# A change to a kernel

A Trainium2 kernel in Tile for eight cores. Each change is traced through the code before it is run; then its result is given, and at the end why.

## The inputs

From the reference program:

~~~python
kernel_name = 'mk_recurrent_d2_jaxref_r4_41cfc6'
~~~

The reference program's inputs, by name, type and shape, before any split over the cores:

~~~text
L0_attn_x: bfloat16 [4, 1024, 256]
L0_attn_qkv_w: bfloat16 [256, 768]
L0_attn_qkv_b: bfloat16 [768]
L0_attn_proj_w: bfloat16 [256, 256]
L0_attn_proj_b: bfloat16 [256]
L0_attn_rel_bias: bfloat16 [127, 16]
L0_ffn_w_router: bfloat16 [256, 32]
L0_ffn_w_gate: bfloat16 [32, 256, 256]
L0_ffn_w_up: bfloat16 [32, 256, 256]
L0_ffn_w_down: bfloat16 [32, 256, 256]
L1_attn_Wq: bfloat16 [256, 256]
L1_attn_bq: bfloat16 [256]
L1_attn_Wk: bfloat16 [256, 256]
L1_attn_bk: bfloat16 [256]
L1_attn_Wv: bfloat16 [256, 256]
L1_attn_bv: bfloat16 [256]
L1_ffn_Wg: bfloat16 [256, 8]
L1_ffn_bg: bfloat16 [8]
L1_ffn_W1: bfloat16 [8, 256, 1024]
L1_ffn_b1: bfloat16 [8, 1024]
L1_ffn_W2: bfloat16 [8, 1024, 256]
L1_ffn_b2: bfloat16 [8, 256]
~~~

## The kernel

This version passes the check below. Parts that the changes do not touch are left out, as marked.

~~~python
from contextlib import ExitStack
import numpy as np
import ml_dtypes
import concourse.bass as bass
import concourse.tile as tile
from concourse import mybir
F32 = mybir.dt.float32
BF = mybir.dt.bfloat16
U32 = mybir.dt.uint32
AF = mybir.ActivationFunctionType
OP = mybir.AluOpType
AX = mybir.AxisListType
GROUPS = [list(range(8))]
NB = 129
def input_shard_spec():
    ax = ("core_a", "core_b", "hbm")
    return {
        "L0_attn_x": (("core_a", "core_b"), "hbm", None),
        "L0_ffn_w_gate": (ax, None, None),
        "L0_ffn_w_up": (ax, None, None),
        "L0_ffn_w_down": (ax, None, None),
    }
def _consts():
    bf = ml_dtypes.bfloat16
    p = np.arange(128)
    ident = np.eye(128)
    ustrict = (p[:, None] < p[None, :]).astype(np.float64)
    uincl = (p[:, None] <= p[None, :]).astype(np.float64)
    nlow = -(p[:, None] >= p[None, :]).astype(np.float64)
    ones = np.ones((128, 128))
    seg = np.tile((np.arange(128) % 32 != 0)[None, :], (128, 1))
    iorow = np.repeat(np.arange(192)[None, :], 128, 0)
    ca = np.concatenate([ident, ones, iorow], 1).astype(bf)
    seg8 = np.tile((np.arange(64) % 8 != 0)[None, :], (128, 1))
    cb = np.concatenate([ustrict, uincl, nlow, seg, seg8], 1).astype(bf)
# ... lines 36 to 49 left out
    iota32 = np.tile(1.0 * ex, (128, 1))
    B1 = np.tile(1024.0 * e4 + 128 * core, (128, 1))
    B2 = np.tile(4096.0 + 32 * e4 - 128 - 1024 * e4, (128, 1))
    coef = np.tile(128.0 - 32 * np.arange(4), (128, 1))
    col = np.tile(np.arange(32.0), (128, 1))
    pp = p[:, None].astype(np.float64)
    mh = np.tile(np.array([-0.5] * 4 + [0.5, -1.0, 0, 0]), (128, 1))
# ... lines 57 to 59 left out
    cval = np.tile((np.arange(8) // 2)[None, :], (128, 1))
# ... lines 61 to 72 left out
    def __init__(self, tc, engine):
        self._tc, self._engine = tc, engine
    def __getattr__(self, name):
        fn = getattr(self._engine, name)
        return lambda *a, **k: self._tc.keep_in_program_order(fn(*a, **k))
def kernel(tc, ins, outs):
    nc = tc.nc
    V, S, G, PE = (_InOrder(tc, e) for e in (nc.vector, nc.scalar, nc.gpsimd, nc.tensor))
    SP = nc.sync
# ... lines 82 to 89 left out
    x2_d = nc.dram_tensor("x2_d", [4, 128, 256], BF)
    hsel_d = nc.inline_tensor(hsel_np, name="hsel")
    y_all = nc.dram_tensor("y_all", [5, 8, 128, 256], BF)
    x_all = nc.dram_tensor("x_all", [128, 8, 1024], BF)
    with (
        tc.sbuf_pool(name="sb", bufs=1) as sb,
        tc.sbuf_pool(name="wk", bufs=2) as wk,
        tc.psum_pool(name="pg", bufs=4) as pg,
        ExitStack() as l0ps,
    ):
        pb = l0ps.enter_context(tc.psum_pool(name="pb", bufs=2))
        def T(name, shape, dt=F32, tag=None):
            return sb.tile(shape, dt, name=name, tag=tag or name)
        def P1(shape=(128, 512), dt=F32):
            return pg.tile(list(shape), dt, name="pg1", tag="pg1")
        def P2(shape=(128, 1024), dt=F32):
            return pb.tile(list(shape), dt, name="pb1", tag="pb1")
        def AG(dst, src, pattern, stream, sizes=None):
            with tc.collective(replica_groups=GROUPS, shared_outs=[dst], sems=1, stream=stream) as cc:
                (recv,) = cc.sems
                inc = cc.remote_dma_broadcast_einops(dst, src, remote_sem=recv, repeat=pattern)
                cc.wait_inc(recv, inc, acquire=[dst])
# ... lines 112 to 130 left out
        rb = ins["L0_attn_rel_bias"][:, :]
        SP.dma_start(out=relT[:].rearrange("q j h -> q (j h)"), in_=bass.AP(rb.tensor, rb.offset, [[16, 64], [1, 1024]]))
        hsel = T("hsel", [16, 1024], BF)
        SP.dma_start(out=hsel[:], in_=hsel_d[:, :])
        def hold(inst, after, why):
            tc.add_manual_dep(
                inst.ins, after.ins.name, mybir.DependencyInfo(mybir.DependencyClass.Sync, mybir.DependencyReason.DATA), reason=why
            )
        wg = T("wg", [128, 4, 2, 256], BF)
# ... lines 140 to 151 left out
        b2r = T("b2r", [8, 256], BF)
        it512 = T("it512", [128, 512], mybir.dt.int16)
        W1 = T("W1", [128, 8, 2, 1024], BF)
        W2 = T("W2", [128, 8, 8, 256], BF)
        def load_l0(after, which):
            for t, n in which:
                if n in ("gate", "up", "down"):
                    i = SP.dma_start(out=t[:].rearrange("p e k f -> p (e k) f"), in_=ins["L0_ffn_w_" + n][:, :, :].rearrange("e (k p) f -> p (e k) f", p=128))
                elif n == "w":
                    i = SP.dma_start(out=t[:], in_=ins["L0_attn_proj_w"][:, :].rearrange("(k p) e -> p k e", p=128))
                else:
                    i = SP.dma_start(out=t[:], in_=ins["L0_attn_proj_b"][:].unsqueeze(0))
                hold(i, after, "behind the routing exchange")
        def load_one(chain, o, i):
            d = SP.dma_start(out=o, in_=i)
            hold(d, chain[-2], "two loads in flight")
            chain.append(d)
# ... lines 169 to 181 left out
        def load_w(after, es):
            chain = [after, after]
            ld = lambda o, i: load_one(chain, o, i)
            for e in es:
                ld(W1[:, e], ins["L1_ffn_W1"][e].rearrange("(k p) f -> p k f", p=128))
                ld(W2[:, e], ins["L1_ffn_W2"][e].rearrange("(t p) d -> p t d", p=128))
        ident, ones, iorow, io192 = ca[:, 0:128], ca[:, 128:256], ca[:, 256:384], ca[:, 256:448]
        ustr, uinc, nlow, seg = (cb[:, 128 * i : 128 * i + 128] for i in range(4))
        iota32, B1, B2 = cs[:, 0:32], cs[:, 32:64], cs[:, 64:96]
# ... lines 191 to 193 left out
        myexp, prior, carsel = pc[:, 0:4], pc[:, 4:12], pc[:, 12:20]
        mm, tp = PE.matmul, PE.transpose
        vB = T("vB", [128, 8, 8, 2, 17], BF)
        G.memset(vB[:], 0.0)
# ... lines 198 to 200 left out
        G.memset(exc[:, 0, :], 0.0)
        bias = T("bias", [64, 16, 64], BF)
        G.tensor_copy(out=bias[:], in_=relT[:, ::-1, :].rearrange("q j h -> q h j"))
        i2 = T("i2", [64, 2, 64], BF)
        for w in range(2):
            G.tensor_copy(out=i2[:, w, :], in_=ident[0:64, 0:64])
        def transpose_all(src, nm, tag=None):
            dst = T(nm, [128, 2, 512], BF, tag=tag)
            for k in range(2):
                pt = P1((128, 1024), BF)
                for c in range(4):
                    tp(out=pt[:, c * 128 : c * 128 + 128], in_=src[:, c, k * 128 : k * 128 + 128], identity=ident)
                (S.copy if k else V.tensor_copy)(out=dst[:, k, :], in_=pt[:, 0:512])
            return dst
# ... lines 215 to 219 left out
        def spin(n):
            jt = P1()
            for _ in range(n):
                mm(jt[:], junk[:, 0:128], junk[:], start=True, stop=True)
        spin(3)
        S.activation(out=warm[:], in_=one512[:, 0:1], func=AF.Sqrt)
        swp = P1()
        for k in range(2):
            mm(swp[:, 0:32], ones, wr[:, k, :], start=(k == 0), stop=(k == 1))
        ast = T("ast", [128, 4, 6])
        mv1 = T("mv1", [128, 4, 2])
# ... lines 231 to 237 left out
        V.tensor_copy(out=whl[:, :, 0, :], in_=wcn[:])
        V.tensor_tensor(out=whl[:, :, 1, :], in0=wcn[:], in1=whl[:, :, 0, :], op=OP.subtract)
        xT = T("xT", [128, 2, 512], BF)
        for k in range(2):
            pt = P1((128, 1024), BF)
            for c in range(4):
                tp(out=pt[:, c * 128 : c * 128 + 128], in_=x_sb[:, c, k * 128 : k * 128 + 128], identity=ident)
            (V.tensor_copy if k == 0 else S.copy)(out=xT[:, k, :], in_=pt[:, 0:512])
        iox = T("iox", [128, 128, 32], BF)
        def fill_iox(q):
            S.copy(out=iox[:, :, 8 * q : 8 * q + 8], in_=iorow.unsqueeze(2).to_broadcast([128, 128, 8]))
        fill_iox(0)
        for c in range(2, 4):
# ... lines 251 to 262 left out
        for c in range(4):
            V.max(out=mx8[:, c, :], in_=lg[:, c, :])
        for c in range(4):
            V.max_index(out=ix8[:, c, :], in_max=mx8[:, c, :], in_values=lg[:, c, :])
        pay = T("pay", [128, 4])
        V.tensor_copy(out=pay[:], in_=ix8[:, :, 0])
        ev = T("ev", [128, 8, 4])
        spin(3)
        with tc.collective(replica_groups=GROUPS, shared_outs=[ev[:]], sems=1, stream="idx") as cc:
            (recv,) = cc.sems
            inc = cc.remote_dma_broadcast_einops(ev[:], pay[:], remote_sem=recv, repeat="R p f -> S p R f")
            S.activation(out=rs1[:], in_=rs1[:], func=AF.Sqrt)
            fill_iox(1)
            fill_iox(2)
# ... lines 277 to 284 left out
            V.tensor_tensor(
                out=oh[:], in0=iota32.unsqueeze(1).to_broadcast(B432), in1=pay[:].unsqueeze(2).to_broadcast(B432), op=OP.is_equal
            )
            for c in range(4):
                G.tensor_tensor(out=exc[:, c + 1, :], in0=exc[:, c, :], in1=oh[:, c, :], op=OP.add)
            cc.wait_inc(recv, inc, acquire=[ev[:]])
        with tc.collective(replica_groups=GROUPS, shared_outs=[x_all[:, :, :]], sems=1, stream="xall") as cc:
# ... lines 292 to 294 left out
            pt = P1((128, 1024), BF)
            tp(out=pt[:, 0:6], in_=bq6[:], identity=ident[0:6, 0:6])
            V.tensor_scalar(bcol[:, 0:2], pt[:, 0:2], 0.25, None, OP.mult)
            V.tensor_copy(out=bcol[:, 2:6], in_=pt[:, 2:6])
# ... lines 299 to 305 left out
            def qk(m, o):
                pp_ = P1()
                cc_ = slice(o + m * 128, o + m * 128 + 128)
                for k in range(2):
                    mm(pp_[:], wqkv[:, k, cc_], xnT[:, k, :], start=(k == 0), stop=(k == 1))
                if o == 0:
                    S.activation(out=qT[:, m, :], in_=pp_[:], func=AF.Identity, scale=0.25, bias=bcol[:, m : m + 1])
                else:
                    S.activation(out=kT[:, m, :], in_=pp_[:], func=AF.Identity, bias=bcol[:, 2 + m : 3 + m])
            def kmask(engine, m, hs):
                ks = kT[:, m, :].rearrange("p (w k) -> p w k", w=8)
                for h in hs:
                    if engine is S:
                        S.activation(out=kM[:, m, :, h, :], in_=ks, func=AF.Copy, scale=hmask[:, h : h + 1])
                    else:
                        engine.tensor_scalar(kM[:, m, :, h, :], ks, hmask[:, h : h + 1], None, OP.mult)
# ... lines 322 to 324 left out
            MB = T("MB", [128, 2, 4, 32], BF)
            M = T("M", E3, BF)
            V.tensor_tensor(
                out=M[:], in0=evf.unsqueeze(1).to_broadcast(E3), in1=myexp.unsqueeze(2).to_broadcast(E3), op=OP.is_equal
            )
            Mf = M[:].rearrange("p e j -> p (e j)")
            sc = T("sc", [128, 128], BF)
            V.tensor_tensor_scan(out=sc[:], data0=seg, data1=Mf, initial=0.0, op0=OP.mult, op1=OP.add)
            posg = P1()
            mm(posg[:, 0:128], nlow, Mf, start=True, stop=False)
            mm(posg[:, 0:128], ones, sc[:], start=False, stop=True)
            pg3 = posg[:, 0:128].rearrange("p (e j) -> p e j", e=4)
            V.scalar_tensor_tensor(out=MB[:, 0], in0=pg3, scalar=160.0, in1=M[:], op0=OP.is_lt, op1=OP.mult)
            V.scalar_tensor_tensor(out=MB[:, 1], in0=pg3, scalar=128.0, in1=MB[:, 0], op0=OP.is_ge, op1=OP.mult)
            R2 = T("R2", E3)
            V.tensor_tensor(out=R2[:], in0=pg3, in1=MB[:, 0], op=OP.mult)
            R1 = T("R1", E3)
            V.tensor_tensor(out=R1[:], in0=MB[:, 1], in1=coef.unsqueeze(2).to_broadcast(E3), op=OP.mult)
            V.tensor_tensor(out=R2[:], in0=R2[:], in1=R1[:], op=OP.subtract)
            row = T("row", [128, 32], BF)
            with nc.allow_low_precision("rows below 128 are exact in bf16"):
                V.tensor_reduce(out=row[:], in_=R2[:].rearrange("p e j -> p j e"), axis=AX.X, op=OP.add)
            RH = T("RH", [128, 2, 2, 4, 32], BF)
            MB8 = MB[:].rearrange("p a e j -> p (a e) j")
            G.tensor_tensor(
                out=RH[:, 0].rearrange("p a e j -> p (a e) j"), in0=MB8, in1=colv.unsqueeze(1).to_broadcast([128, 8, 32]), op=OP.mult
            )
            G.tensor_scalar(RH[:, 1].rearrange("p a e j -> p (a e) j"), MB8, pv, None, OP.mult)
            OHs = T("OHs", [128, 128, 32], BF)
            for q in range(4):
                js = slice(8 * q, 8 * q + 8)
                V.tensor_tensor(
                    out=OHs[:, :, js], in0=iox[:, :, js], in1=row[:, js].unsqueeze(1).to_broadcast([128, 128, 8]), op=OP.is_equal
                )
            qk(0, 0)
            qk(1, 256)
            qk(1, 0)
            posp = P1()
            mm(posp[:, 0:160], ones, exc[:].rearrange("p c e -> p (c e)"), start=True, stop=False)
            mm(posp[:, 0:128], ustr, oh[:].rearrange("p c e -> p (c e)"), start=False, stop=True)
            pay2 = T("pay2", [128, 32])
            S.copy(out=pay2[:], in_=posp[:, 128:160])
# ... lines 367 to 386 left out
            ids = T("ids", [128, 1])
            V.tensor_reduce(out=ids[:], in_=idl[:, 4:8], axis=AX.X, op=OP.add)
            V.tensor_copy(out=idx[:, 4:5], in_=ids[:])
            V.tensor_tensor(out=idx[:, 0:4], in0=idl[:, 0:4], in1=idl[:, 4:8], op=OP.subtract)
            kmask(V, 1, (0, 1, 2, 3))
            kmask(G, 1, (4,))
            kmask(S, 1, (5, 6, 7))
            S.activation(out=warm[:], in_=one512[:, 0:1], func=AF.Exp)
            cc.wait_inc(recv, inc, acquire=[x_all[:, :, :]])
        xg = T("xg", [128, 5, 256], BF)
        xrows = x_all[:, :, :].rearrange("p r (c d) -> (p r c) d", c=4)
        gats = []
        for t in (4, 0, 1, 2, 3):
            gat = G.indirect_dma_start(
                out=xg[:, t, :], out_offset=None, in_=xrows, in_offset=bass.IndirectOffsetOnAxis(ap=idx[:, t : t + 1], axis=0)
            )
            gats.append(gat)
# ... lines 404 to 408 left out
        def v_proj(wq):
            pp_ = P1()
            for w in range(4):
                ww = 4 * wq + w
                for h2 in range(2):
                    o_ = pp_[64 * h2 : 64 * h2 + 64, w * 128 : w * 128 + 128]
                    for k in range(2):
                        mm(o_, xnT[:, k, 64 * ww : 64 * ww + 64], wv4[:, k, h2], start=(k == 0), stop=(k == 1))
            for h2 in range(2):
                ps = slice(64 * h2, 64 * h2 + 64)
                S.copy(out=vB[ps, 4 * wq : 4 * wq + 4, :, h2, 0:16], in_=pp_[ps, :].rearrange("p (w a d) -> p w a d", w=4, a=8))
# ... lines 420 to 423 left out
        at = {}
        def a_scores(pr):
            sp = P2()
            at[pr] = {"sp": sp}
            for m in range(2):
                sl = sp[:, 512 * m : 512 * m + 512]
                for w2 in range(2):
                    w = 2 * pr + w2
                    mm(
                        sl[64 * w2 : 64 * w2 + 64, :],
                        qT[:, m, 64 * w : 64 * w + 64],
                        kM[:, m, w].rearrange("p h k -> p (h k)"),
                        start=True,
                        stop=False,
                    )
                mm(sl, i2[:].rearrange("p a b -> p (a b)"), bias[:, 8 * m : 8 * m + 8, :].rearrange("p h k -> p (h k)"), start=False, stop=True)
            smx = wk.tile([128, 16], BF, name="smx", tag="smx")
            with nc.allow_low_precision("softmax is invariant to the shift; bf16 max"):
                V.tensor_reduce(out=smx[:], in_=sp[:].rearrange("p (h k) -> p h k", h=16), axis=AX.X, op=OP.max, negate=True)
            at[pr]["smx"] = smx
        def a_max(pr):
            sp, smx = at[pr]["sp"], at[pr]["smx"]
            ptm = P1((128, 1024), BF)
            tp(out=ptm[0:16, 0:128], in_=smx[:], identity=ident)
            mT = wk.tile([16, 128], BF, name="mT", tag="mT")
            V.tensor_copy(out=mT[:], in_=ptm[0:16, 0:128])
            at[pr]["mT"] = mT
        def a_exp(pr):
            sp, mT = at[pr]["sp"], at[pr]["mT"]
            for m in range(2):
                mm(sp[:, 512 * m : 512 * m + 512], mT[:], hsel[:, 512 * m : 512 * m + 512], start=False, stop=True, skip_group_check=True)
            pe_ = wk.tile([128, 1024], BF, name="pe_", tag="pe_")
            S.activation(out=pe_[:], in_=sp[:], func=AF.Exp)
            at[pr]["pe"] = pe_
        def a_tr(pr):
            pe_ = at[pr]["pe"]
            pt = P1((128, 1024), BF)
            for hp in range(8):
                tp(out=pt[:, hp * 128 : hp * 128 + 128], in_=pe_[:, hp * 128 : hp * 128 + 128], identity=ident)
            pT = wk.tile([128, 1024], BF, name="pT", tag="pT")
            V.tensor_copy(out=pT[:], in_=pt[:])
            at[pr]["pT"] = pT
        def a_av(pr):
            pT = at[pr]["pT"]
            op_ = P1()
            for w2 in range(2):
                w = 2 * pr + w2
                for hp in range(8):
                    mm(
                        op_[64 * w2 : 64 * w2 + 64, hp * 34 : hp * 34 + 34],
                        pT[:, hp * 128 + 64 * w2 : hp * 128 + 64 * w2 + 64],
                        vB[:, w, hp].rearrange("p a b -> p (a b)"),
                        start=True,
                        stop=True,
                    )
            o3 = op_[:, 0:272].rearrange("p (h d) -> p h d", h=16)
            rc = wk.tile([128, 16], F32, name="rc", tag="rc")
            V.reciprocal(out=rc[:], in_=o3[:, :, 16])
            V.tensor_tensor(
                out=aob[:, pr, :].rearrange("p (h d) -> p h d", h=16),
                in0=o3[:, :, 0:16],
                in1=rc[:].unsqueeze(2).to_broadcast([128, 16, 16]),
                op=OP.mult,
            )
        def a_aoT(pr):
            pt2 = P1((128, 1024), BF)
            for k in range(2):
                tp(out=pt2[:, k * 128 : k * 128 + 128], in_=aob[:, pr, k * 128 : k * 128 + 128], identity=ident)
            S.copy(out=aoT[:, :, pr * 128 : pr * 128 + 128], in_=pt2[:, 0:256].rearrange("p (k n) -> p k n", k=2))
        def a_out(pr):
            pp_ = P1()
            for k in range(2):
                mm(pp_[:, 0:256], aoT[:, k, pr * 128 : pr * 128 + 128], wp[:, k, :], start=(k == 0), stop=False)
            mm(pp_[:, 0:256], one512[:, 0:128], bpp[:], start=False, stop=True)
            S.mul(out=sO[:, pr, :], in_=pp_[:, 0:256], mul=0.5)
        WF = T("WF", [128, 3, 2, 258], BF)
        bF = T("bF", [1, 3, 258], BF)
        bhT = T("bhT", [128, 2, 3], BF)
        def wfreq(i):
            for m in range(2):
                pp_ = P1()
                for k in range(2):
                    mm(pp_[:, 0:258], whr[:, i, k, m * 128 : m * 128 + 128], fwd[:, k, :], start=(k == 0), stop=(k == 1))
                S.copy(out=WF[:, i, m, :], in_=pp_[:, 0:258])
            pp_ = P1()
            for k in range(2):
                mm(pp_[0:1, 0:258], bhT[:, k, i : i + 1], fwd[:, k, :], start=(k == 0), stop=(k == 1))
            S.copy(out=bF[:, i, :], in_=pp_[0:1, 0:258])
# ... lines 512 to 514 left out
        def x_tr(t):
            pt = P1((128, 1024), BF)
            for k in range(2):
                tp(out=pt[:, k * 128 : k * 128 + 128], in_=xg[:, t, k * 128 : k * 128 + 128], identity=ident)
            if t == 4:
                V.tensor_copy(out=xgT[:, :, :, 128:160], in_=pt[:, 0:256].rearrange("p (k e n) -> p k e n", k=2, e=4))
            else:
                V.tensor_copy(out=xgT[:, :, t, 0:128], in_=pt[:, 0:256].rearrange("p (k n) -> p k n", k=2))
        def f_up(e):
            for f in range(2):
                gu2 = P1()
                gp, up = gu2[:, 0:160], gu2[:, 160:320]
                for w, pp_ in ((wg, gp), (wu, up)):
                    for k in range(2):
                        mm(pp_, w[:, e, k, f * 128 : f * 128 + 128], xgT[:, k, e, :], start=(k == 0), stop=(k == 1))
                th = wk.tile([128, 160], F32, name="th", tag="th")
                S.activation(out=th[:], in_=gp, func=AF.Tanh, scale=0.5)
                gu = wk.tile([128, 160], F32, name="gu", tag="gu")
                V.scalar_tensor_tensor(out=gu[:], in0=th[:], scalar=1.0, in1=gp, op0=OP.add, op1=OP.mult)
                V.scalar_tensor_tensor(out=hx[:, e, f, :], in0=gu[:], scalar=0.5, in1=up, op0=OP.mult, op1=OP.mult)
        def f_down(e):
            yp = P1()
            for f in range(2):
                mm(yp[:, 0:256], hx[:, e, f, 0:128], wd[:, e, f, :], start=(f == 0), stop=(f == 1))
            S.copy(out=y_sb[:, e, :], in_=yp[:, 0:256])
        lpos = T("lpos", [128, 4])
        V.tensor_tensor(out=tmp[:], in0=oh[:], in1=lposp[:], op=OP.mult)
        V.tensor_reduce(out=lpos[:], in_=tmp[:], axis=AX.X, op=OP.add)
        b1s = T("b1s", [128, 4])
        b2s = T("b2s", [128, 4])
        for dst, Bx in ((b1s, B1), (b2s, B2)):
            V.tensor_tensor(out=tmp[:], in0=oh[:], in1=Bx.unsqueeze(1).to_broadcast(B432), op=OP.mult)
            V.tensor_reduce(out=dst[:], in_=tmp[:], axis=AX.X, op=OP.add)
        spin(4)
        a_scores(0)
# ... lines 550 to 563 left out
        lm = T("lm", B432)
        V.tensor_tensor(out=lm[:], in0=lg, in1=mx8[:, :, 0:1].to_broadcast(B432), op=OP.subtract)
        zs = T("zs", [128, 4])
        for c in range(4):
            S.activation(out=lm[:, c, :], in_=lm[:, c, :], func=AF.Exp, scale=rs1[:, c : c + 1], accum_out=zs[:, c : c + 1])
        gate = T("gate", [128, 4])
        f_up(2)
# ... lines 571 to 574 left out
        V.reciprocal(out=gate[:], in_=zs[:])
        pbm = T("pbm", [128, 32, 8])
        V.tensor_tensor(
            out=pbm[:], in0=ecnt[:].rearrange("p r e -> p e r"), in1=prior.unsqueeze(1).to_broadcast([128, 32, 8]), op=OP.mult
        )
        pbase = T("pbase", [128, 32])
        V.tensor_reduce(out=pbase[:], in_=pbm[:], axis=AX.X, op=OP.add)
        V.tensor_tensor(out=tmp[:], in0=oh[:], in1=pbase[:].unsqueeze(1).to_broadcast(B432), op=OP.mult)
        gpos = T("gpos", [128, 4])
        V.tensor_reduce(out=gpos[:], in_=tmp[:], axis=AX.X, op=OP.add)
        V.tensor_tensor(out=gpos[:], in0=gpos[:], in1=lpos[:], op=OP.add)
        ge = T("ge", [128, 4])
        V.scalar_tensor_tensor(out=ge[:], in0=gpos[:], scalar=160.0, in1=gate[:], op0=OP.is_lt, op1=OP.mult)
        V.tensor_scalar(gpos[:], gpos[:], 159.0, None, OP.min)
        hr = T("hr", [128, 4])
        V.scalar_tensor_tensor(out=hr[:], in0=gpos[:], scalar=128.0, in1=b2s[:], op0=OP.is_ge, op1=OP.mult)
        V.tensor_tensor(out=b1s[:], in0=gpos[:], in1=b1s[:], op=OP.add)
        hidx = T("hidx", [128, 4], U32)
        V.tensor_tensor(out=hidx[:], in0=hr[:], in1=b1s[:], op=OP.add)
# ... lines 594 to 596 left out
        f_down(3)
        yo = P1()
        for e in range(4):
            for f in range(2):
                mm(yo[32 * e : 32 * e + 32, 0:256], hx[:, e, f, 128:160], wd[:, e, f, :], start=(f == 0), stop=(f == 1))
        ylast = S.copy(out=y_sb[:, 4, :], in_=yo[:, 0:256])
        ydst = [y_all[t, :, :, :] for t in range(5)]
        with tc.collective(replica_groups=GROUPS, shared_outs=ydst, sems=1, stream="y") as cc:
            (recv,) = cc.sems
            inc = 0
# ... lines 607 to 625 left out
            for k in range(2):
                tp(out=pt[:, 4 * k : 4 * k + 3], in_=bhr[:, k * 128 : k * 128 + 128], identity=ident[0:3, 0:3])
            S.copy(out=bhT[:], in_=pt[:, 0:8].rearrange("p (k n) -> p k n", k=2)[:, :, 0:3])
            b1T = T("b1T", [128, 64])
            pt = P1((128, 1024), BF)
            tp(out=pt[:, 0:64], in_=b1r[:], identity=ident[0:64, 0:64])
            S.copy(out=b1T[:], in_=pt[:, 0:64])
            a_tr(3)
            a_av(2)
# ... lines 635 to 642 left out
        for c in range(4):
            ygat = G.indirect_dma_start(
                out=yt[:, c, :], out_offset=None, in_=yrows, in_offset=bass.IndirectOffsetOnAxis(ap=hidx[:, c : c + 1], axis=0)
            )
        load_w(ygat, range(1, 8))
        x2 = T("x2", [128, 4, 256], tag="wg")
        xn2 = T("xn2", [128, 4, 256], BF, tag="qT")
        x2T = T("x2T", [128, 2, 512], BF, tag="kT")
        bst = T("bst", [128, 4, 6])
        mv2 = T("mv2", [128, 4, 2])
        rs2 = T("rs2", [128, 4])
        def x2_a(c):
            r = wk.tile([128, 256], F32, name="r", tag="r")
            V.scalar_tensor_tensor(out=r[:], in0=yt[:, c, :], scalar=ge[:, c : c + 1], in1=xn[:, c, :], op0=OP.mult, op1=OP.add)
            th2 = wk.tile([128, 256], F32, name="th2", tag="th2")
            S.activation(out=th2[:], in_=r[:], func=AF.Tanh, scale=0.5)
            rr[c] = (r, th2)
        def x2_b(cs):
# ... lines 661 to 674 left out
        def x2_c(c):
            cc_ = slice(c, c + 1)
            V.tensor_scalar(xn2[:, c, :], x2[:, c, :], mv2[:, cc_, 0], rs2[:, cc_], OP.subtract, OP.mult)
            pt = P1((128, 1024), BF)
            for k in range(2):
                tp(out=pt[:, k * 128 : k * 128 + 128], in_=xn2[:, c, k * 128 : k * 128 + 128], identity=ident)
            S.copy(out=x2T[:, :, c * 128 : c * 128 + 128], in_=pt[:, 0:256].rearrange("p (k n) -> p k n", k=2))
        rr = {}
        x2_a(0)
# ... lines 684 to 699 left out
        for c in range(4):
            for k in range(2):
                mm(gl[:, c, :], x2T[:, k, c * 128 : c * 128 + 128], wg1[:, k, :], start=(k == 0), stop=False)
            mm(gl[:, c, :], one512[:, 0:128], bg1[:], start=False, stop=True)
        l0ps.close()
        pa = l0ps.enter_context(tc.psum_pool(name="pa", bufs=1))
        B48 = [128, 4, 8]
        l1 = T("l1", B48)
        V.tensor_copy(out=l1[:], in_=gl)
        m8 = T("m8", B48)
        i8 = T("i8", B48, U32)
        for c in range(4):
            V.max(out=m8[:, c, :], in_=l1[:, c, :])
        for c in range(4):
            V.max_index(out=i8[:, c, :], in_max=m8[:, c, :], in_values=l1[:, c, :])
        pe1 = T("pe1", B48)
        V.tensor_tensor(out=pe1[:], in0=m8[:], in1=m8[:, :, 0:1].to_broadcast(B48), op=OP.subtract)
        S.activation(out=pe1[:], in_=pe1[:], func=AF.Exp)
        z1 = T("z1", [128, 4])
        V.tensor_reduce(out=z1[:], in_=pe1[:], axis=AX.X, op=OP.add)
        if2 = T("if2", [128, 4, 2])
        V.tensor_copy(out=if2[:], in_=i8[:, :, 0:2])
        den = T("den", [128, 4])
        V.tensor_scalar(den[:], pe1[:, :, 1], 1.0, None, OP.add)
        V.scalar_tensor_tensor(out=den[:], in0=z1[:], scalar=1e-8, in1=den[:], op0=OP.mult, op1=OP.add)
        V.reciprocal(out=den[:], in_=den[:])
        w12 = T("w12", [128, 4, 2])
        V.tensor_tensor(out=w12[:], in0=pe1[:, :, 0:2], in1=den[:].unsqueeze(2).to_broadcast([128, 4, 2]), op=OP.mult)
        E8 = [128, 8, 8]
        ifj = if2[:].rearrange("p c k -> p (c k)")
        M2 = T("M2", E8, BF)
        V.tensor_tensor(
            out=M2[:], in0=ifj.unsqueeze(1).to_broadcast(E8), in1=iota32[:, 0:8].unsqueeze(2).to_broadcast(E8), op=OP.is_equal
        )
        M2f = M2[:].rearrange("p e j -> p (e j)")
        sc2 = T("sc2", [128, 64], BF)
        V.tensor_tensor_scan(out=sc2[:], data0=seg8, data1=M2f, initial=0.0, op0=OP.mult, op1=OP.add)
        wj = w12[:].rearrange("p c k -> p (c k)")
        wh = T("wh", [128, 8], BF)
        wl = T("wl", [128, 8])
        V.tensor_copy(out=wh[:], in_=wj)
        V.tensor_tensor(out=wl[:], in0=wj, in1=wh[:], op=OP.subtract)
        RH2 = T("RH2", [128, 4, 8, 8], BF)
        V.tensor_tensor(out=RH2[:, 0], in0=M2[:], in1=cval.unsqueeze(1).to_broadcast(E8), op=OP.mult)
        G.tensor_scalar(RH2[:, 1], M2[:], p1v, None, OP.mult)
        V.tensor_tensor(out=RH2[:, 2], in0=M2[:], in1=wh[:].unsqueeze(1).to_broadcast(E8), op=OP.mult)
        V.tensor_tensor(out=RH2[:, 3], in0=M2[:], in1=wl[:].unsqueeze(1).to_broadcast(E8), op=OP.mult)
        f = T("f", [128, 4, 3, 2, NB], BF, tag="vB")
        hr_ = T("hr_", [128, 4, 5, NB], tag="kM")
        mag, raw = hr_[:, :, 0:3, :], hr_[:, :, 3:5, :]
        xk = T("xk", [128, 4, 2, NB], BF, tag="aob")
        s1 = T("s1", [128, 4, 256], BF, tag="wd")
        def cmul(dst, a, b, conj):
            ta = wk.tile([128, 2, NB], F32, name="ta", tag="th")
            tb = wk.tile([128, 2, NB], F32, name="tb", tag="gu")
            V.tensor_tensor(out=ta[:], in0=a, in1=b, op=OP.mult)
            V.tensor_tensor(out=tb[:, 0, :], in0=a[:, 0, :], in1=b[:, 1, :], op=OP.mult)
            V.tensor_tensor(out=tb[:, 1, :], in0=a[:, 1, :], in1=b[:, 0, :], op=OP.mult)
            V.tensor_tensor(out=dst[:, 0, :], in0=ta[:, 0, :], in1=ta[:, 1, :], op=OP.add if conj else OP.subtract)
            V.tensor_tensor(out=dst[:, 1, :], in0=tb[:, 1, :], in1=tb[:, 0, :], op=OP.subtract if conj else OP.add)
        xk2 = lambda c: xk[:, c].rearrange("p a n -> p (a n)")
        def freq(c, i):
            pp_ = P1()
            for k in range(2):
                mm(pp_[:, 0:258], x2T[:, k, c * 128 : c * 128 + 128], WF[:, i, k, :], start=(k == 0), stop=False)
            mm(pp_[:, 0:258], one512[:, 0:128], bF[:, i, :], start=False, stop=True)
            S.copy(out=f[:, c, i].rearrange("p a n -> p (a n)"), in_=pp_[:, 0:258])
        def power(c):
            sq = wk.tile([128, 3, 2, NB], F32, name="sq", tag="pe_")
            V.tensor_tensor(out=sq[:], in0=f[:, c], in1=f[:, c], op=OP.mult)
            V.tensor_tensor(out=mag[:, c], in0=sq[:, :, 0, :], in1=sq[:, :, 1, :], op=OP.add)
            cmul(raw[:, c], f[:, c, 1], f[:, c, 2], False)
        def units():
            mflat = mag[:].rearrange("p c b n -> p c (b n)")
            S.activation(out=mflat, in_=mflat, func=AF.Sqrt)
            V.tensor_scalar(mflat, mflat, 1e-8, None, OP.add)
            V.tensor_tensor(out=mag[:, :, 1, :], in0=mag[:, :, 1, :], in1=mag[:, :, 2, :], op=OP.mult)
            V.reciprocal(out=mag[:, :, 1, :], in_=mag[:, :, 1, :])
            for c in range(4):
                V.tensor_tensor(out=xk[:, c], in0=raw[:, c], in1=mag[:, c, 1, :].unsqueeze(1).to_broadcast([128, 2, NB]), op=OP.mult)
        def units_q():
            for c in range(4):
                V.reciprocal(out=mag[:, c, 0, :], in_=mag[:, c, 0, :])
        tall = T("tall", [128, 8, 2])
        cd = T("cd", [128, 2, 2, 128], BF)
        def carry():
            totp = P1()
            for b in range(2):
                for c in range(4):
                    mm(totp[:, b : b + 1], xk2(c)[:, 128 * b : 128 * b + 128], ones[:, 0:1], start=(c == 0), stop=(c == 3))
            tot = T("tot", [128, 2])
            V.tensor_copy(out=tot[:], in_=totp[:, 0:2])
            AG(tall[:], tot[:], "R p f -> S p R f", "car")
            cm = T("cm", [128, 8, 2])
            G.tensor_tensor(out=cm[:], in0=tall[:], in1=carsel.unsqueeze(2).to_broadcast([128, 8, 2]), op=OP.mult)
            car = T("car", [128, 2])
            V.tensor_reduce(out=car[:], in_=cm[:].rearrange("p r b -> p b r"), axis=AX.X, op=OP.add)
            carh = T("carh", [128, 2], BF)
            carl = T("carl", [128, 2])
            V.tensor_copy(out=carh[:], in_=car[:])
            carf = T("carf", [128, 2])
            V.tensor_copy(out=carf[:], in_=carh[:])
            V.tensor_tensor(out=carl[:], in0=car[:], in1=carf[:], op=OP.subtract)
            for b in range(2):
                G.tensor_scalar(cd[:, b, 0, :], ident, carf[:, b : b + 1], None, OP.mult)
                G.tensor_scalar(cd[:, b, 1, :], ident, carl[:, b : b + 1], None, OP.mult)
        ob = {}
        def unbind_a(c):
            cp = P1()
            mm(cp[:, 0:258], uinc, xk2(c), start=True, stop=False)
            for c2 in range(c):
                mm(cp[:, 0:258], ones, xk2(c2), start=False, stop=False)
            for b in range(2):
                for a in range(2):
                    mm(cp[:, 128 * b : 128 * b + 128], ones, cd[:, b, a, :], start=False, stop=(a == 1 and b == 1))
            o_ = wk.tile([128, 2, NB], BF, name="o_", tag="o_")
            oc = wk.tile([128, 2, NB], F32, name="oc", tag="r")
            cmul(oc[:], cp[:, 0:258].rearrange("p (a n) -> p a n", a=2), f[:, c, 0], True)
            V.tensor_tensor(out=o_[:], in0=oc[:], in1=mag[:, c, 0, :].unsqueeze(1).to_broadcast([128, 2, NB]), op=OP.mult)
            ob[c] = o_
        def unbind_b(c):
            of = ob[c][:].rearrange("p a n -> p (a n)")
            pt2 = P1((128, 1024), BF)
            for k in range(2):
                tp(out=pt2[:, k * 128 : k * 128 + 128], in_=of[:, k * 128 : k * 128 + 128], identity=ident)
            oT = wk.tile([128, 2, 128], BF, name="oT", tag="oT")
            V.tensor_copy(out=oT[:], in_=pt2[:, 0:256].rearrange("p (k n) -> p k n", k=2))
            ob[c] = oT
        def unbind_c(c):
            oT = ob[c]
            pp_ = P1()
            for k in range(2):
                mm(pp_[:, 0:256], oT[:, k, :], inv[:, k, :], start=(k == 0), stop=(k == 1))
            V.tensor_scalar(s1[:, c, :], pp_[:, 0:256], 0.5, None, OP.mult)
        freq(0, 0)
        freq(0, 1)
        freq(0, 2)
        posq = P1()
        mm(posq[:, 0:64], nlow, M2f, start=True, stop=False)
        mm(posq[:, 0:64], ones, sc2[:], start=False, stop=True)
        pm = T("pm", E8)
        V.scalar_tensor_tensor(
            out=pm[:], in0=posq[:, 0:64].rearrange("p (e j) -> p e j", e=8), scalar=255.0, in1=M2[:], op0=OP.min, op1=OP.mult
        )
        row2 = T("row2", [128, 8])
        V.tensor_reduce(out=row2[:], in_=pm[:].rearrange("p e j -> p j e"), axis=AX.X, op=OP.add)
        OH2 = T("OH2", [128, 8, 192], BF, tag="OHs")
        for j in range(8):
            V.tensor_scalar(OH2[:, j, :], io192, row2[:, j : j + 1], None, OP.is_equal)
        freq(1, 0)
        freq(1, 1)
        slp = P1()
        RJ = lambda j: RH2[:].rearrange("p q e j -> p (q e) j")[:, :, j]
        for j in range(8):
            mm(slp[:, 0:32], OH2[:, j, 0:128], RJ(j), start=(j == 0), stop=(j == 7))
        for h in range(2):
            for j in range(8):
                mm(slp[64 * h : 64 * h + 64, 32:64], OH2[:, j, 128:192], RJ(j), start=(j == 0), stop=(j == 7))
        sl = T("sl", [128, 2, 4, 8])
        V.tensor_copy(out=sl[:].rearrange("p a q e -> p (a q e)"), in_=slp[:, 0:64])
        tv = T("tv", [128, 12])
        ws = T("ws", [128, 12])
        V.scalar_tensor_tensor(out=tv[:, 0:8], in0=sl[:, 0, 0], scalar=128.0, in1=sl[:, 0, 1], op0=OP.mult, op1=OP.add)
        for h in range(2):
            ps = slice(64 * h, 64 * h + 64)
            ev_ = lambda q: sl[ps, 1, q].rearrange("p (b t) -> p b t", t=2)[:, :, h]
            V.scalar_tensor_tensor(out=tv[ps, 8:12], in0=ev_(0), scalar=128.0, in1=ev_(1), op0=OP.mult, op1=OP.add)
        ix2 = T("ix2", [128, 12], U32)
        V.tensor_scalar(ix2[:], tv[:], -1.0, 0.0, OP.add, OP.max)
        xg2 = T("xg2", [128, 12, 256], BF, tag="iox")
        order = []
        for b in range(4):
            order += [2 * b, 8 + b, 2 * b + 1]
        x2rows = x2_d[:, :, :].rearrange("c p d -> (c p) d")
        for t in order:
            gi = G.indirect_dma_start(
                out=xg2[:, t, :], out_offset=None, in_=x2rows, in_offset=bass.IndirectOffsetOnAxis(ap=ix2[:, t : t + 1], axis=0)
            )
            for x_ in xrow:
                hold(gi, x_, "rows written")
        V.tensor_tensor(out=ws[:, 0:8], in0=sl[:, 0, 2], in1=sl[:, 0, 3], op=OP.add)
        for h in range(2):
            ps = slice(64 * h, 64 * h + 64)
            ev_ = lambda q: sl[ps, 1, q].rearrange("p (b t) -> p b t", t=2)[:, :, h]
            V.tensor_tensor(out=ws[ps, 8:12], in0=ev_(2), in1=ev_(3), op=OP.add)
        PTt = [T("PT0", [128, 4, 512], BF, tag="wu")] + [T("PT%d" % i, [128, 2, 512], BF, tag=g) for i, g in enumerate(("xg", "xgT", "hx", "y_sb"), 1)]
        PT = [PTt[0][:, i] for i in range(4)] + [PTt[1 + i // 2][:, i % 2] for i in range(8)]
        PT = {t: PT[n] for n, t in enumerate(order)}
        def place(t):
            V.tensor_scalar(PT[t], it512[:], tv[:, t : t + 1], None, OP.is_equal)
        freq(1, 2)
        for i in range(3):
            freq(2, i)
        cw = T("cw", B48)
        ok = [T("ok0", B48), T("ok1", B48)]
        for k in range(2):
            V.tensor_tensor(
                out=ok[k][:],
                in0=iota32[:, 0:8].unsqueeze(1).to_broadcast(B48),
                in1=if2[:, :, k : k + 1].to_broadcast(B48),
                op=OP.is_equal,
            )
            V.tensor_tensor(out=ok[k][:], in0=ok[k][:], in1=w12[:, :, k : k + 1].to_broadcast(B48), op=OP.mult)
        V.tensor_tensor(out=cw[:], in0=ok[0][:], in1=ok[1][:], op=OP.add)
        cwb = T("cwb", B48, BF)
        V.tensor_copy(out=cwb[:], in_=cw[:])
        cwT = T("cwT", [8, 512], BF)
        pt = P1((128, 1024), BF)
        for c in range(4):
            tp(out=pt[0:8, c * 128 : c * 128 + 128], in_=cwb[:, c, :], identity=ident)
        S.copy(out=cwT[:], in_=pt[0:8, 0:512])
        acc = pa.tile([128, 1024], F32, name="acc", tag="acc")
        for b in range(2):
            mm(acc[:, 512 * b : 512 * b + 512], junk[:, 0:128], junk[:], start=True, stop=False)
        ac = lambda c: acc[:, 256 * c : 256 * c + 256]
        for c in range(4):
            mm(ac(c), cwT[:, c * 128 : c * 128 + 128], b2r[:], start=False, stop=False)
        x2g = T("x2g", [128, 2, 8, 192], BF, tag="OHs")
        hTs, yb = {}, {}
        def g_tr(t):
            pt = P1((128, 1024), BF)
            for k in range(2):
                tp(out=pt[:, k * 128 : k * 128 + 128], in_=xg2[:, t, k * 128 : k * 128 + 128], identity=ident)
            if t < 8:
                V.tensor_copy(out=x2g[:, :, t, 0:128], in_=pt[:, 0:256].rearrange("p (k n) -> p k n", k=2))
            else:
                e = 2 * (t - 8)
                V.tensor_copy(out=x2g[:, :, e : e + 2, 128:192], in_=pt[:, 0:256].rearrange("p (k e n) -> p k e n", k=2, e=2))
        def up(e):
            hTs[e] = T("hT", [128, 8, 192], BF, tag=("wqkv", "whr")[e % 2])
            for q in range(4):
                pp_ = P1()
                for f2 in range(2):
                    ft = 2 * q + f2
                    for k in range(2):
                        mm(pp_[:, 192 * f2 : 192 * f2 + 192], W1[:, e, k, ft * 128 : ft * 128 + 128], x2g[:, k, e, :], start=(k == 0), stop=(k == 1))
                for f2 in range(2):
                    ft = 2 * q + f2
                    S.activation(out=hTs[e][:, ft, :], in_=pp_[:, 192 * f2 : 192 * f2 + 192], func=AF.Gelu_apprx_tanh, bias=b1T[:, e * 8 + ft : e * 8 + ft + 1])
        def evac(t, yp):
            y_ = wk.tile([128, 256], BF, name="y2", tag="y2")
            S.activation(out=y_[:], in_=yp, func=AF.Copy, scale=ws[:, t : t + 1])
            yb[t] = y_
        def down(e):
            yA = py.tile([128, 256], F32, name="yA", tag="yA")
            for ft in range(8):
                mm(yA[:], hTs[e][:, ft, 0:128], W2[:, e, ft, :], start=(ft == 0), stop=(ft == 7))
            evac(e, yA[:])
            if e % 2 == 0:
                yb["B"] = py.tile([128, 256], F32, name="yB", tag="yB")
            h = e % 2
            for ft in range(8):
                mm(yb["B"][64 * h : 64 * h + 64, :], hTs[e][:, ft, 128:192], W2[:, e, ft, :], start=(ft == 0), stop=(ft == 7))
            if h:
                evac(8 + e // 2, yb["B"][:])
        def combine(t, last=False):
            for c in range(4):
                mm(ac(c), PT[t][:, c * 128 : c * 128 + 128], yb[t][:], start=False, stop=False)
        py = l0ps.enter_context(tc.psum_pool(name="py", bufs=1))
        power(0)
        for t in order[0:3]:
            g_tr(t)
        power(1)
        for e in range(8):
            up(e)
            if e == 0:
                for i in range(3):
                    freq(3, i)
                for t in order[3:5]:
                    g_tr(t)
                for t in order[0:3]:
                    place(t)
                power(2)
            elif 2 * e + 1 < 8 or e < 7:
                nxt = e + 2
                if nxt < 8:
                    for t in ((nxt, 8 + nxt // 2) if nxt % 2 == 0 else (nxt,)):
                        g_tr(t)
                if e + 1 < 8:
                    for t in ((e + 1, 8 + (e + 1) // 2) if (e + 1) % 2 == 0 else (e + 1,)):
                        if t not in order[0:3]:
                            place(t)
            if e == 1:
                power(3)
            if e == 2:
                units()
            if e > 0:
                down(e - 1)
            if e > 1:
                combine(e - 2)
                if e % 2 and e > 2:
                    combine(8 + (e - 3) // 2)
            if e == 3:
                carry()
                units_q()
            if e == 4:
                unbind_a(0)
            if e == 5:
                unbind_a(1)
                unbind_b(0)
            if e == 6:
                unbind_a(2)
                unbind_b(1)
                unbind_c(0)
                unbind_a(3)
            if e == 7:
                unbind_b(2)
                unbind_c(1)
        unbind_b(3)
        unbind_c(2)
        down(7)
        combine(6)
        unbind_c(3)
        combine(7)
        combine(11)
        for b in range(2):
            mm(acc[:, 512 * b : 512 * b + 512], junk[:, 0:128], junk[:], start=False, stop=True)
        fin = T("fin", [128, 4, 256], BF, tag="xT")
        for c in range(4):
            th3 = wk.tile([128, 256], F32, name="th2", tag="th2")
            S.activation(out=th3[:], in_=ac(c), func=AF.Tanh, scale=0.5)
            r = wk.tile([128, 256], F32, name="r3", tag="r")
            V.scalar_tensor_tensor(out=r[:], in0=th3[:], scalar=1.0, in1=ac(c), op0=OP.add, op1=OP.mult)
            V.tensor_tensor(out=r[:], in0=r[:], in1=s1[:, c, :], op=OP.mult)
            V.tensor_tensor(out=fin[:, c, :], in0=r[:], in1=x2[:, c, :], op=OP.add)
        oall = T("oall", [128, 4, 8, 256], BF, tag="kM")
        o4 = out[:, :, :].rearrange("b s d -> (b s) d").rearrange("(r c p) d -> c p r d", r=8, p=128)
        odst = [oall[:, c] for c in range(4)]
        with tc.collective(replica_groups=GROUPS, shared_outs=odst, sems=4, stream="out") as cc:
            incs = []
            for c in range(4):
                incs.append(cc.remote_dma_broadcast_einops(odst[c], fin[:, c, :], remote_sem=cc.sems[c], repeat="R p f -> S p R f"))
            for c in range(4):
                cc.wait_inc(cc.sems[c], incs[c], acquire=[odst[c]])
        for c in range(4):
            SP.dma_start(out=o4[c], in_=oall[:, c])
~~~

## The check

Each version is built for the chip and then run in the instruction-level simulator with its race detector on. The run must end, and the outputs must be finite and agree with the reference within bounds. A version can fail by a data race, a semaphore race, a deadlock, NaN or inf, wrong values, a read of memory that it has not written, or a refusal by the build. The simulator fills memory that was never written with NaN and refuses most reads of bytes that still belong to an earlier tile. Tile gives a tile its slot at its first write; tiles of one tag take their slots in the order in which the code first writes them, while other ready work may be reordered; a deadlock over slots is found when the kernel is built. The race detector takes semaphore waits and drains, with what follows from them, as order. Queue order serves between TensorE's matmuls and transposes, except in the row-tile case below; on another engine it does not order a compute instruction's write after an earlier compute instruction's read, whatever the distance. It also counts as data races, when nothing orders them, two engines on one PSUM bank and 32-partition quadrant, reads included; two matmuls from different row tiles of one tiling mode into one bank and quadrant; and two Pool instructions in which different Q7 cores both read or both write the same 16 partitions, the cores being counted from each operand's start partition. A wait on an engine's compute instruction covers its earlier compute instructions. Most reads of SBUF or PSUM bytes last written under another tensor's name are refused, padding included.

## Change 1, to the kernel above

~~~diff
--- before.py
+++ after.py
@@ -843,6 +843,11 @@
         )
         row2 = T("row2", [128, 8])
         V.tensor_reduce(out=row2[:], in_=pm[:].rearrange("p e j -> p j e"), axis=AX.X, op=OP.add)
+        hk = T("hk", [128, 8])
+        V.tensor_scalar(hk[:], row2[:], 140.0, 255.0, OP.is_ge, OP.mult)
+        V.tensor_tensor(out=row2[:], in0=row2[:], in1=hk[:], op=OP.add)
+        lost = T("lost", [128, 8])
+        V.tensor_scalar(lost[:], row2[:], 140.0, None, OP.is_ge)
         OH2 = T("OH2", [128, 8, 192], BF, tag="OHs")
         for j in range(8):
             V.tensor_scalar(OH2[:, j, :], io192, row2[:, j : j + 1], None, OP.is_equal)
@@ -901,6 +906,17 @@
             )
             V.tensor_tensor(out=ok[k][:], in0=ok[k][:], in1=w12[:, :, k : k + 1].to_broadcast(B48), op=OP.mult)
         V.tensor_tensor(out=cw[:], in0=ok[0][:], in1=ok[1][:], op=OP.add)
+        lostk = lost[:].rearrange("p (c k) -> p c k", c=4)
+        cwo = T("cwo", B48)
+        for k in range(2):
+            V.tensor_tensor(out=ok[k][:], in0=ok[k][:], in1=lostk[:, :, k : k + 1].to_broadcast(B48), op=OP.mult)
+        V.tensor_tensor(out=cwo[:], in0=ok[0][:], in1=ok[1][:], op=OP.add)
+        lsum = T("lsum", [128, 1], BF)
+        V.tensor_reduce(out=lsum[:], in_=lost[:], axis=AX.X, op=OP.max)
+        nlp = P1()
+        mm(nlp[0:1, 0:1], lsum[:], ones[:, 0:1], start=True, stop=True)
+        nlost = T("nlost", [1, 1], mybir.dt.int32)
+        V.tensor_copy(out=nlost[:], in_=nlp[0:1, 0:1])
         cwb = T("cwb", B48, BF)
         V.tensor_copy(out=cwb[:], in_=cw[:])
         cwT = T("cwT", [8, 512], BF)
@@ -955,6 +971,28 @@
         def combine(t, last=False):
             for c in range(4):
                 mm(ac(c), PT[t][:, c * 128 : c * 128 + 128], yb[t][:], start=False, stop=False)
+        def overflow():
+            ET = mybir.EngineType
+            n = nc.values_load(nlost[0:1, 0:1], engines=(ET.PE, ET.DVE, ET.Activation), min_val=0, max_val=128)
+            with tc.If(n > 0):
+                for e in range(8):
+                    for c in range(4):
+                        hy = T("hO", [128, 10, 128], BF, tag="iox")
+                        hO, y_ = hy[:, 0:8], hy[:, 8:10].rearrange("p a n -> p (a n)")
+                        for q in range(2):
+                            pp_ = P1()
+                            for f4 in range(4):
+                                for k in range(2):
+                                    ft = 4 * q + f4
+                                    nc.tensor.matmul(pp_[:, 128 * f4 : 128 * f4 + 128], W1[:, e, k, ft * 128 : ft * 128 + 128], x2T[:, k, c * 128 : c * 128 + 128], start=(k == 0), stop=(k == 1))
+                            for f4 in range(4):
+                                ft = 4 * q + f4
+                                nc.scalar.activation(out=hO[:, ft, :], in_=pp_[:, 128 * f4 : 128 * f4 + 128], func=AF.Gelu_apprx_tanh, bias=b1T[:, e * 8 + ft : e * 8 + ft + 1])
+                        yo = P1()
+                        for ft in range(8):
+                            nc.tensor.matmul(yo[:, 0:256], hO[:, ft, :], W2[:, e, ft, :], start=(ft == 0), stop=(ft == 7))
+                        nc.vector.tensor_scalar(y_, yo[:, 0:256], cwo[:, c, e : e + 1], None, OP.mult)
+                        nc.tensor.matmul(ac(c), ident, y_, start=False, stop=False)
         py = l0ps.enter_context(tc.psum_pool(name="py", bufs=1))
         power(0)
         for t in order[0:3]:
@@ -1005,6 +1043,7 @@
             if e == 7:
                 unbind_b(2)
                 unbind_c(1)
+                overflow()
         unbind_b(3)
         unbind_c(2)
         down(7)
~~~

### Trace

1. The hunks in order.
 - Hunk 1: two [128,8] fp32 tiles `hk` and `lost`; `row2` is rewritten in place before `OH2` reads it.
 - Hunk 2: `cwo` [128,4,8], `ok[0]`/`ok[1]` rewritten in place, `lsum` [128,1] BF by `tensor_reduce`, one `P1()` bank `nlp`, and `nlost` [1,1] int32.
 - Hunk 3: `overflow()`: `values_load` on PE, DVE and Activation, then `tc.If(n > 0)`. It holds 32 trips that use tag "iox", pool `pg`, `W1`, `W2`, `x2T`, `b1T`, `cwo`, `ident` and `acc`.
 - Hunk 4: `overflow()` is called at the end of trip e == 7, before `unbind_b(3)`, `down(7)`, `combine(6)`, `combine(7)` and `combine(11)`.

2. Rank arithmetic in hunk 1. `posq` is `nlow` times `M2f` plus `ones` times `sc2`. That is the running count through column j, minus the members of column j at this partition or above, so it is a zero-based rank. `row2` takes the rank of the one expert in column j. Rank 139 gives `hk` 0 and stays 139. Rank 140 gives 255 and becomes 395. The cap 255 becomes 510. `io192` ends at 191, so columns with rank 140 or more match no slot. `lost` is taken after the addition, and 395 ≥ 140 gives 1. `row2` is read and rewritten on one engine. The Trainium skill warns that the Vector pipeline flush alone does not make a read after a write safe, but Tile tracks these accesses and emits the waits. The arithmetic closes.

3. What happens to an empty slot? `tv` is 0 where no row matches, and `V.tensor_scalar(ix2[:], tv[:], -1.0, 0.0, OP.add, OP.max)` clamps to row 0. `ws` is also 0 there, so `evac` writes zero. Slots 140 to 191 contribute nothing and remain written. This closes.

4. Column order of `lost`. `M2` uses `ifj = if2[:].rearrange("p c k -> p (c k)")`, so j = 2c + k. `lostk` is `"p (c k) -> p c k", c=4`, the same order. `cw` is formed from `ok` before the second loop multiplies `ok` by `lostk`, so the `b2r` term keeps its full weight. `cwo` has the lost weight per chunk and expert, and leaves out b2, which is already in `acc`. This closes.

5. `V.tensor_reduce(out=lsum[:], in_=lost[:], axis=AX.X, op=OP.max)` writes a BF tile. Does the builder accept it? There are two other BF reductions in the printed code. `row` is wrapped in `with nc.allow_low_precision("rows below 128 are exact in bf16")`. `smx` is a negated max and is wrapped in `nc.allow_low_precision("softmax is invariant to the shift; bf16 max")`. The other printed reductions write fp32 tiles: `ids`, `lpos`, `b1s`, `b2s`, `pbase`, `gpos`, `z1`, `row2` and `car`. The new one is the only BF reduction outside such a context, and no enclosing `with` is opened around it in the printed lines. The values 0 and 1 are exact, but a check on the output dtype does not know that. The wrapped max indicates that max is not exempt. The Trainium skill does not say what the builder checks. This stays open as the leading suspicion.

6. Count and register. `mm(nlp[0:1, 0:1], lsum[:], ones[:, 0:1], start=True, stop=True)` has K = 128 and M = N = 1, with both operands BF in SBUF. The result is at most 128, within `max_val=128`. `V.tensor_copy` from PSUM to int32 in SBUF is legal, since Vector may read PSUM. `nlost` is written well before trip 7. The load is a tracked read. This closes.

7. Shapes in the If body. `pp_` is 512 fp32: four blocks of 128 columns fill one 2 KiB bank. Each block finishes k = 0 and k = 1 before the next `start=True`. The Trainium skill says that a start clears written-bits over the whole bank but not data, so the finished blocks keep their values. Activations read after all eight matmuls. `yo` uses 256 columns over eight ft steps. `y_` is two rows of 128, flattened to 256, and matches `ac(c)`. `ident` with `y_` gives y itself. This closes.

8. Accumulation in `acc`. The banks were opened by `junk` with `start=True, stop=False`; `b2r`, `combine` and now the overflow matmuls use `start=False`. The closing `junk` matmul comes after. All writers are TensorE with 128-row operands, so queue order serves. The group is still open at trip 7. This closes.

9. Slots of "iox". The previous tile is `xg2`, read by `g_tr`. At e == 5, nxt = 7 is the last call; at e == 6, nxt = 8 calls none. So every read of `xg2` is written before the block. `hy` is 10*128*2 = 2560 bytes against 8192 for `iox`. The first trip takes the slot from `xg2`; trip 2 waits for the matmuls on `hO` and `y_` of trip 1; trip 32 does the same. Nothing after asks for the tag. This closes.

10. Slots of `pg`. Before the block, `unbind_b(2)` and `unbind_c(1)` have consumers written already. Within a trip three banks are asked for of four, each consumed in the same trip. A block scheduled as a unit therefore has no reader outside itself for its banks. No cycle is visible.

11. Are the outside operands still live? `x2T` carries tag "kT", and no later printed tile takes that tag; `s1` takes "wd", the PT tiles take "wu", "xg", "xgT", "hx" and "y_sb". `W1` and `W2` have tags of their own, and expert 7 is needed by `up(7)` and `down(7)` in any case. Names match. This closes.

12. Engines inside the If are PE, Activation and DVE, exactly the three given registers. The raw `nc.tensor`, `nc.scalar` and `nc.vector` calls skip the program-order wrapper inside the block, and Tile still tracks their data dependencies. The wrapper's chain spans the block from before to after. How the builder treats that edge is not shown. It is a risk, without a line that convicts it.

13. Space. New persistent tiles come to about 32 + 32 + 128 bytes plus two tiny tiles; growth is a few hundred bytes and the total cannot be formed.

14. Weighing. The arithmetic, slots, PSUM and race checks close on printed lines. Two items remain: the unwrapped BF reduction in step 5 and the If interplay in step 12. The first would be met at build, on every schedule, before anything runs, and the passing code's own wrap around a BF max supports it. It is inferred and not proved. The forecast is a build refusal at the `lsum` reduction.

Verdict before the run: the build refuses it (chance of passing: 40 in 100).

### Result

The version passed the check.

## Why change 1 passed

A near version deadlocked:

~~~text
concourse.bass_interp.DeadlockException: Deadlock detected!
Tile y2_1983 (needed by I-1946, BassTileConditionalBlock from kernel.py::977) is waiting for a slot of tag 'y2' (without tag= or offset=, a tile's tag is its name) of pool 'wk' (bufs=2); only 1 of that tag's slots is held (by y2_1906), but this control-flow block can't start until as many are free as its body uses.
If the tiles on a line above must be live at the same time, raise bufs= for their tag or give some of them another tag.
Core 0, ins I-3196, InstMatmult from kernel.py::77 deadlocked waiting for instruction I-3184, InstMatmult from kernel.py::77 to start in instruction I-3196
[cut]
~~~

From that version to this one:

~~~diff
--- before.py
+++ after.py
@@ -978,5 +978,6 @@
                 for e in range(8):
                     for c in range(4):
-                        hO = T("hO", [128, 8, 128], BF, tag="iox")
+                        hy = T("hO", [128, 10, 128], BF, tag="iox")
+                        hO, y_ = hy[:, 0:8], hy[:, 8:10].rearrange("p a n -> p (a n)")
                         for q in range(2):
                             pp_ = P1()
@@ -984,14 +985,13 @@
                                 for k in range(2):
                                     ft = 4 * q + f4
-                                    mm(pp_[:, 128 * f4 : 128 * f4 + 128], W1[:, e, k, ft * 128 : ft * 128 + 128], x2T[:, k, c * 128 : c * 128 + 128], start=(k == 0), stop=(k == 1))
+                                    nc.tensor.matmul(pp_[:, 128 * f4 : 128 * f4 + 128], W1[:, e, k, ft * 128 : ft * 128 + 128], x2T[:, k, c * 128 : c * 128 + 128], start=(k == 0), stop=(k == 1))
                             for f4 in range(4):
                                 ft = 4 * q + f4
-                                S.activation(out=hO[:, ft, :], in_=pp_[:, 128 * f4 : 128 * f4 + 128], func=AF.Gelu_apprx_tanh, bias=b1T[:, e * 8 + ft : e * 8 + ft + 1])
+                                nc.scalar.activation(out=hO[:, ft, :], in_=pp_[:, 128 * f4 : 128 * f4 + 128], func=AF.Gelu_apprx_tanh, bias=b1T[:, e * 8 + ft : e * 8 + ft + 1])
                         yo = P1()
                         for ft in range(8):
-                            mm(yo[:, 0:256], hO[:, ft, :], W2[:, e, ft, :], start=(ft == 0), stop=(ft == 7))
-                        y_ = wk.tile([128, 256], BF, name="y2", tag="y2")
-                        V.tensor_scalar(y_[:], yo[:, 0:256], cwo[:, c, e : e + 1], None, OP.mult)
-                        mm(ac(c), ident, y_[:], start=False, stop=False)
+                            nc.tensor.matmul(yo[:, 0:256], hO[:, ft, :], W2[:, e, ft, :], start=(ft == 0), stop=(ft == 7))
+                        nc.vector.tensor_scalar(y_, yo[:, 0:256], cwo[:, c, e : e + 1], None, OP.mult)
+                        nc.tensor.matmul(ac(c), ident, y_, start=False, stop=False)
         py = l0ps.enter_context(tc.psum_pool(name="py", bufs=1))
         power(0)
~~~

The likeliest place to break was slot supply for the block. The near version's message states the rule: a control-flow block cannot start until as many slots of a tag are free as its body uses. That version took `y_ = wk.tile([128, 256], BF, name="y2", tag="y2")` inside the If, and `wk` has `bufs=2`. When `overflow()` is reached at e == 7, `down(6)` has run `evac(6, ...)`, while `combine(6)`, which reads that tile, is written after the block, on the ordered PE wrapper. So one y2 slot stays held, while the body's 32 y2 tiles use both. By elimination `y2_1906` is that tile: the earlier y2 tiles have their readers, `combine(5)` and `combine(10)` the last of them, written before the block.

The passing version needs no y2 slot: `hO, y_ = hy[:, 0:8], hy[:, 8:10]...` lives in tag "iox". Its earlier tile `xg2` is last read by `g_tr(7)` at e == 5, before the block. The `pg` banks asked for before it, in `unbind_b(2)` and `unbind_c(1)`, have their readers written before it too, so all four can be freed.

The near diff also replaced `mm`, `S` and `V` by raw `nc` calls. The message's fourth line names two matmuls from the wrapper; whether the raw calls were needed as well was not run separately.

On a chip. No chip run of this version is shown, and a pass in the simulator leaves that open.

The trace in hindsight. Step 5 went wrong. It took `V.tensor_reduce(out=lsum[:], ..., op=OP.max)` for a likely refusal because the BF maximum `smx` stands under `nc.allow_low_precision`. It assumed that a context which is present is required. Nothing shown states what that context guards; the run shows that the builder accepts this BF maximum without it. Step 12 left the wrapper as a risk without testing it; the passing run contradicts a build failure there. Step 8 is also wrong in saying that all writers of `acc` have 128-row operands: the `b2r` matmuls contract over the 8 rows of `cwT` and `b2r`. They stood in the passing kernel already, and the run reports no race there.

Steps 9 and 10 closed the real hazard only in part. Step 9's `xg2` argument is right. Step 10 counted "three banks" per trip, but by the message the block needs free slots for its body, so the sound reason is that earlier `pg` readers all precede it. No step asked why `y_` sits inside `hy` and not in "y2". The call `combine(6)` after `overflow()` would have shown that.

To carry over. When a Tile If is added between a tile's write and its later read, list every tag the body allocates and check that as many of its slots can be free as the body uses, counting as held any tile of that tag that still has a reader written after the block and kept behind it, as by the ordered wrapper here.
